# A change to a kernel

A Trainium2 kernel in raw Bass. Each change is traced through the code before it is run; then its result is given, and at the end why.

## The inputs

From the reference program:

~~~python
kernel_name = 'mk_early_fusion_d1_tok_img1024_r4_a06761'
~~~

The reference program's inputs, by name, type and shape:

~~~text
x: float32 [16, 3, 96, 96]
txt: float32 [16, 77, 256]
L0_tok_ln1_g: float32 [768]
L0_tok_ln1_b: float32 [768]
L0_tok_W_proj: float32 [768, 256]
L0_tok_b_proj: float32 [256]
L0_tok_ln2_g: float32 [256]
L0_tok_ln2_b: float32 [256]
L0_tok_cls_token: float32 [1, 1, 256]
L0_tok_pos_emb: float32 [1, 37, 256]
L0_attn_w_attn: float32 [768, 256]
L0_attn_w_proj: float32 [256, 256]
L0_ffn_gate_w: float32 [256, 8]
L0_ffn_w1: float32 [8, 256, 1024]
L0_ffn_b1: float32 [8, 1024]
L0_ffn_w2: float32 [8, 1024, 256]
L0_ffn_b2: float32 [8, 256]
~~~

## The kernel

This version passes the check below. Parts that the changes do not touch are left out, as marked.

~~~python
from contextlib import ExitStack
import concourse.bass as bass
from concourse import mybir
ALU = mybir.AluOpType
ACT = mybir.ActivationFunctionType
AX = mybir.AxisListType
F32 = mybir.dt.float32
BF16 = mybir.dt.bfloat16
I32 = mybir.dt.int32
U32 = mybir.dt.uint32
LN_EPS = 1e-5
MASKED = -1e30
def loop_by(unroll, eng, count, step):
    rest = count % unroll
    for n in range(unroll + rest):
        step(n, n % unroll)
    with eng.Fori(1, count // unroll) as i:
        for n in range(rest, rest + unroll):
            step(unroll * i + n, n % unroll)
def fusion_program(nc, x, txt, ln1_g, ln1_b, w_patch, b_patch, ln2_g, ln2_b, cls_token, pos_emb,
                   w_attn, w_proj, gate_w, w1, b1, w2, b2, out):
    B, C, HH, _ = x.shape
    S, E = txt.shape[1:]
    PS = 16
    G = HH // PS
    T = 1 + G * G + S
    R = B * G
    PD = C * PS * PS
    PC = PD // 128
    EC = E // 128
    H, DK = 16, E // 16
    X, _, F = w1.shape
    FC = F // 128
    SLOT = 128
    NBLK = (B * T + X * (SLOT - 1)) // SLOT
    NBLK += NBLK % 2
    NFULL = -(-B * T // SLOT)
    RES = E
    NOBODY = 1 << 20
    RING = 4
    PIECES = 3
    HG = 4
    NG = H // HG
    token_rows = nc.dram_tensor("token_rows", [B * T, 2 * E], F32)
    patch_rows = nc.dram_tensor("patch_rows", [G, R, E], F32)
    out_rows = out.rearrange("b t d -> (b t) d")
    with ExitStack() as ctx:
        def sb(name, shape, dt=F32):
            return ctx.enter_context(nc.sbuf_tensor(name, shape, dt))
        def sem(name):
            return ctx.enter_context(nc.semaphore(name))
# ... lines 52 to 57 left out
        def carver(room):
            taken = [0]
            def carve(width):
                taken[0] += width
                assert taken[0] <= room.shape[1]
                return room[:, taken[0] - width:taken[0]]
            return carve
# ... lines 65 to 71 left out
        WORK = 7184
# ... lines 73 to 94 left out
        in_slot = carve(B * SLOT // 2).bitcast(BF16).rearrange("p (b s) -> p b s", b=B)[0:T]
# ... lines 96 to 111 left out
        before = sb("before", [T, T], BF16)
        ones_bf = sb("ones_bf", [T, T], BF16)
# ... lines 114 to 131 left out
        logits = sb("logits", [T, B, X])
        lmax = sb("lmax", [T, B])
        lexp = sb("lexp", [T, B, X])
        lsum = sb("lsum", [T, B])
        lkey = sb("lkey", [T, B, X])
        lfirst = sb("lfirst", [T, B])
        chosen = sb("chosen", [T, B, X])
        chosen_bf = sb("chosen_bf", [T, B, X], BF16)
        expert_no = sb("expert_no", [T, X])
        filled = sb("filled", [T, NFULL])
        many = sb("many", [T, X, NFULL])
        count = sb("count", [T, X])
        nblk = sb("nblk", [T, X])
        blk_end = sb("blk_end", [T, X])
        start = sb("start", [T, X])
        slot_of = sb("slot_of", [T, B, X])
# ... lines 148 to 150 left out
        slot_f = sb("slot_f", [T, 2, B])
        slot_no = sb("slot_no", [T, SLOT])
        blk_no = sb("blk_no", [T, NBLK])
        in_blk = sb("in_blk", [T, B, NBLK], BF16)
        tags = sb("tags", [T, B, 2 + PIECES], BF16)
        weight = sb("weight", [T, B])
# ... lines 157 to 160 left out
        slot_weight = sb("slot_weight", [SLOT, NBLK])
        blk_cmp = sb("blk_cmp", [1, NBLK, X])
        blk_ex_f = sb("blk_ex_f", [1, NBLK])
        blk_ex = sb("blk_ex", [1, NBLK], I32)
        ones_f = sb("ones_f", [T, X])
        bank = [ctx.enter_context(nc.psum_tensor(f"bank{i}", [128, 512], F32)) for i in range(8)]
# ... lines 167 to 178 left out
        ld_b2 = sem("ld_b2")
# ... lines 180 to 233 left out
        logit_ps = sem("logit_ps")
        logit_kept = sem("logit_kept")
        r_chain = sem("r_chain")
        l_shifted = sem("l_shifted")
        l_exp = sem("l_exp")
        chosen_done = sem("chosen_done")
        rank_ps = sem("rank_ps")
        tokens_tagged = sem("tokens_tagged")
        weights_tagged = sem("weights_tagged")
        tokens_ps = sem("tokens_ps")
        weights_ps = sem("weights_ps")
        from_row_done = sem("from_row_done")
        to_row_done = sem("to_row_done")
        blk_ex_done = sem("blk_ex_done")
# ... lines 248 to 256 left out
        PATCH_LOADS = 16 * (3 * (PC // C) + 1)
        def attention_steps(eng, step):
            for s in range(4):
                step(s, s % 2)
            with eng.Fori(2, B // 2 - 1) as i:
                step(2 * i, 0)
                step(2 * i + 1, 1)
            for s in range(B - 2, B + 3):
                step(s, s % 2)
        def entry(n):
            return n if not isinstance(n, int) or 0 <= n < B else None
        def early(index, least):
            return isinstance(index, int) and index < least
        block = ctx.enter_context(nc.Block())
        @block.sync
        def _(sp):
# ... lines 273 to 276 left out
            sp.wait_ge(cls_done, 1)
            sp.dma_start(rows[0:1, :, :], cls_pos[:, 0:1, :].to_broadcast([1, B, E])).then_inc(ld_txt, 16)
            for w in range(G + 1):
                if w < G:
# ... lines 281 to 291 left out
            def keep(b, par):
                sp.wait_ge(x2n_ready, b + 1)
                sp.dma_start(token_rows[bass.ds(b * T, T), :], x2[:, par, :]).then_inc(st_x2[par], 16)
# ... lines 295 to 299 left out
            sp.wait_ge(proj_ps, B)
            sp.dma_start(b2_bc, b2.partition_broadcast(128)).then_inc(ld_b2, 16)
        @block.gpsimd
        def _(pool):
            pool.memset(ident[:, :], 0.0).then_inc(pool_chain, 1)
            pool.memset(ident_bf[:, :], 0.0).then_inc(pool_chain, 1)
            pool.memset(mask_bf[:, :, :], 0.0).then_inc(pool_chain, 1)
            pool.memset(before[:, :], 1.0).then_inc(pool_chain, 1)
            pool.memset(ones_bf[:, :], 1.0).then_inc(pool_const, 1)
            pool.memset(ones_f[:, :], 1.0)
            pool.memset(ones_row, 1.0).then_inc(pool_const, 1)
            pool.memset(minus_half[:, :], -0.5)
            pool.memset(eps[:, :], LN_EPS).then_inc(pool_const, 1)
            pool.memset(head_of[:, :], 1.0).then_inc(pool_chain, 1)
            pool.wait_ge(pool_chain, 5)
            pool.affine_select(out=ident[:, :], in_=ident[:, :], compare_op=ALU.not_equal, fill=1.0,
# ... lines 316 to 327 left out
            pool.iota(expert_no[:, :], pattern=[[1, X]], base=0, channel_multiplier=0,
                      allow_small_or_imprecise_dtypes=True).then_inc(pool_const, 1)
            pool.iota(filled[:, :], pattern=[[SLOT, NFULL]], base=0, channel_multiplier=0,
                      allow_small_or_imprecise_dtypes=True).then_inc(pool_const, 1)
            pool.iota(blk_no[:, :], pattern=[[1, NBLK]], base=0, channel_multiplier=0,
                      allow_small_or_imprecise_dtypes=True).then_inc(pool_const, 1)
            pool.iota(slot_no[:, :], pattern=[[1, SLOT]], base=0, channel_multiplier=0,
                      allow_small_or_imprecise_dtypes=True).then_inc(pool_const, 1)
            pool.iota(tags[:, :, 0], pattern=[[1, B]], base=1, channel_multiplier=0,
                      allow_small_or_imprecise_dtypes=True).then_inc(pool_const, 1)
            pool.iota(tags[:, :, 1], pattern=[[0, B]], base=0, channel_multiplier=1,
                      allow_small_or_imprecise_dtypes=True).then_inc(pool_const, 1)
            def rstd(mv, rs, chain, base):
                n, m, _ = mv.shape
                pool.tensor_tensor(rs[:, :, 1], mv[:, :, 1], eps[0:n, 0:m], ALU.add).then_inc(chain, 1)
                pool.wait_ge(chain, base + 1)
                pool.tensor_tensor(rs[:, :, 0], rs[:, :, 1], minus_half[0:n, 0:m], ALU.pow).then_inc(chain, 1)
                pool.wait_ge(chain, base + 2)
                return pool.tensor_tensor(rs[:, :, 1], mv[:, :, 0], rs[:, :, 0], ALU.mult)
            def proj_scale(w):
                z = pz[:, w % 2, :]
                pool.wait_ge(pz_normed, w + 1)
                pool.tensor_tensor(z, z, ln2_g_bc, ALU.mult).then_inc(pz_scaled, 1)
                pool.wait_ge(pz_scaled, w + 1)
                pool.tensor_tensor(z, z, pos_bc[:, w, :], ALU.add).then_inc(pz_done, 1)
            def patch_rstd(w):
                pool.wait_ge(px_stats, w + 1)
                rstd(pmv[:, w:w + 1, :], prs[:, w:w + 1, :], px_pool, 2 * w).then_inc(px_rstd, 1)
# ... lines 356 to 374 left out
            def ln1_rstd(n):
                g = slice(LN1_GROUPS[n].start, LN1_GROUPS[n].stop)
                pool.wait_ge(ln1_stats, n + 1)
                rstd(mv1[:, g, :], rs1[:, g, :], ln1_pool, 3 * n).then_inc(ln1_pool, 1)
                pool.wait_ge(ln1_pool, 3 * n + 3)
            def normalise(n, par):
                pool.tensor_tensor(xn[:, par, :], rows[:, n, :],
                                   rs1[:, n, 0:1].to_broadcast([T, E]), ALU.mult).then_inc(xn_scaled, 1)
                pool.wait_ge(xn_scaled, n + 1)
                pool.tensor_tensor(xn[:, par, :], xn[:, par, :],
                                   rs1[:, n, 1:2].to_broadcast([T, E]), ALU.subtract).then_inc(xn_ready, 1)
            ln1_rstd(0)
            normalise(0, 0)
            normalise(1, 1)
            ln1_rstd(1)
            def attention(s, par):
                ahead, b = entry(s + 2), entry(s - 2)
                if ahead is not None:
                    pool.wait_ge(xnT_ps, s + 1)
                    normalise(ahead, par)
                if b is not None:
                    pool.wait_ge(ln2_stats, b + 1)
                    rstd(mv2[:, par:par + 1, :], rs2[:, par:par + 1, :], ln2_pool, 4 * b).then_inc(ln2_pool, 1)
                    pool.wait_ge(ln2_pool, 4 * b + 3)
                    if not early(b, 2):
                        pool.wait_ge(x2T_ps, b - 1)
                    pool.tensor_tensor(x2[:, par, 0:E], x2[:, par, RES:RES + E],
                                       rs2[:, par, 0:1].to_broadcast([T, E]), ALU.mult).then_inc(ln2_pool, 1)
                    pool.wait_ge(ln2_pool, 4 * b + 4)
                    pool.tensor_tensor(x2[:, par, 0:E], x2[:, par, 0:E],
                                       rs2[:, par, 1:2].to_broadcast([T, E]), ALU.subtract).then_inc(x2n_ready, 1)
            attention_steps(pool, attention)
            last_row = pool.to_reg(B * T - 1)
            def load_block(k):
                if k >= RING:
                    pool.wait_ge(blk_done, k - RING + 1)
                pool.indirect_dma_start(
                    out=blk_in[:, k % RING, :], out_offset=None, in_=token_rows[:, :],
                    in_offset=bass.IndirectOffsetOnAxis(ap=from_row[:, k:k + 1].bitcast(U32), axis=0))\
                    .then_inc(ld_blk[k % RING], 16)
            def store_block(k):
                pool.wait_ge(blk_done, k + 1)
                pool.indirect_dma_start(
                    out=out_rows, out_offset=bass.IndirectOffsetOnAxis(ap=to_row[:, k:k + 1].bitcast(U32), axis=0),
                    in_=blk_out[:, k % 2, :], in_offset=None,
                    bounds_check=last_row, oob_is_err=False).then_inc(st_out[k % 2], 16)
# ... lines 421 to 433 left out
        def _(act):
# ... lines 435 to 456 left out
            def patch_evict(w, par):
                act.wait_ge(px_T, w + 1)
                if not early(w, 2):
                    act.wait_ge(pz_ps, w - 1)
                for c in range(PC):
                    src = bank[2 * par + c // 3][:, (c % 3) * R:(c % 3 + 1) * R]
                    ins = act.activation(pxT[:, par, c, :], src, ACT.Identity,
                                         bias=pg[:, 1, c // 2, c % 2:c % 2 + 1],
                                         scale=pg[:, 0, c // 2, c % 2:c % 2 + 1])
                ins.then_inc(px_Tcopied, 1)
# ... lines 467 to 476 left out
            def copy_xnT(n, par):
                act.wait_ge(xnT_ps, n + 1)
                if not early(n, 2):
                    act.wait_ge(v_ps, n - 1)
                act.activation(xnT[:, par, :, :], bank[7][:, 0:EC * T].rearrange("p (k t) -> p k t", k=EC),
                               ACT.Copy).then_inc(xnT_copied, 1)
            copy_xnT(0, 0)
            def attention(s, par):
                n, f, e, b, r = entry(s + 1), entry(s), entry(s - 1), entry(s - 2), entry(s - 3)
                A, BB = bank[0], bank[1]
                def copy_pT(g):
                    act.wait_ge(pT_ps, NG * b + g + 1)
                    if g == 0 and not early(b, 1):
                        act.wait_ge(pv_ps, b)
                    act.activation(probsT[:, HG * g:HG * (g + 1), :],
                                   bank[6 + g % 2][0:T, 0:HG * T].rearrange("p (h t) -> p h t", h=HG),
                                   ACT.Copy).then_inc(pT_copied, 1)
                def exponentiate(g):
                    act.wait_ge(shifted, NG * e + g + 1)
                    p = probs[:, 1 - par, HG * g:HG * (g + 1), :]
                    act.activation(p, p, ACT.Exp, scale=float(DK) ** -0.5).then_inc(exp_done, 1)
                if b is not None:
                    copy_pT(0)
                    copy_pT(1)
                if f is not None:
                    act.wait_ge(qk_ps, f + 1)
                    if not early(f, 1):
                        act.wait_ge(scores_ps, NG * f)
                    act.activation(qT[:, :, :], A[:, 0:EC * T].rearrange("p (k t) -> p k t", k=EC),
                                   ACT.Copy).then_inc(q_copied, 1)
                if b is not None:
                    copy_pT(2)
                    copy_pT(3)
                if e is not None:
                    exponentiate(0)
                    exponentiate(1)
                if n is not None:
                    copy_xnT(n, 1 - par)
                if r is not None:
                    act.wait_ge(x2T_ps, r + 1)
                    if not early(r, 1):
                        act.wait_ge(logit_ps, r)
                    act.activation(x2T[:, :, :], A[:, 0:EC * T].rearrange("p (k t) -> p k t", k=EC),
                                   ACT.Copy).then_inc(x2T_copied, 1)
                if f is not None:
                    act.wait_ge(v_ps, f + 1)
                    if not early(f, 2):
                        act.wait_ge(pv_ps, f - 1)
                    act.activation(v_aug[:, par, :, 0:DK],
                                   BB[0:T, 0:E].rearrange("p (h d) -> p h d", h=H), ACT.Copy)\
                       .then_inc(v_copied, 1)
                if e is not None:
                    exponentiate(2)
                if b is not None:
                    act.wait_ge(oT_ps, b + 1)
                    if not early(b, 1):
                        act.wait_ge(proj_ps, b)
                    act.activation(oT[:, :, :], BB[:, 0:EC * T].rearrange("p (k t) -> p k t", k=EC),
                                   ACT.Copy).then_inc(oT_copied, 1)
                if e is not None:
                    exponentiate(3)
            attention_steps(act, attention)
            act.wait_ge(l_shifted, 1)
            act.activation(lexp[:, :, :], lexp[:, :, :], ACT.Exp).then_inc(l_exp, 1)
            act.wait_ge(blk_ex_done, 1)
            def expert(k, par):
                e = act.value_load(blk_ex[0:1, bass.ds(k, 1)], min_val=0, max_val=X - 1)
                for c in range(FC):
                    if c % 4 == 0:
                        act.wait_ge(hid_ps, 2 * k + c // 4 + 1)
                        if not early(k, 2):
                            act.wait_ge(y_ps, k - 1)
                    ins = act.activation(actT[:, par, c, :],
                                         bank[2 * par + c // 4][:, c % 4 * 128:(c % 4 + 1) * 128],
                                         ACT.Gelu, bias=b1T[:, bass.ds(e * FC + c, 1)])
                    if c % 4 == 3:
                        ins.then_inc(gelu_done, 1)
            loop_by(2, act, NBLK, expert)
        @block.tensor
        def _(pe):
            pe.wait_ge(pool_const, 7)
            def patch_T(w, par):
                pe.wait_ge(px_norm, w + 1)
                if not early(w, 2):
                    pe.wait_ge(px_Tcopied, w - 1)
                for c in range(PC):
                    ins = pe.transpose(bank[2 * par + c // 3][:, (c % 3) * R:(c % 3 + 1) * R],
                                       pxn[:, par, c * 128:(c + 1) * 128], ident[0:R, 0:R])
                ins.then_inc(px_T, 1)
            def patch_mm(w, par):
                pe.wait_ge(px_Tcopied, w + 1)
                if not early(w, 2):
                    pe.wait_ge(pz_normed, w - 1)
                pe.matmul(bank[4 + par][0:R, 0:E], ones_row, b_patch_sb, start=True, stop=False)
                for c in range(PC):
                    ins = pe.matmul(bank[4 + par][0:R, 0:E], pxT[:, par, c, :], w_patch_sb[:, c, :],
                                    start=False, stop=(c == PC - 1))
                ins.then_inc(pz_ps, 1)
# ... lines 575 to 597 left out
            def norm_T(n, par):
                pe.wait_ge(xn_ready, n + 1)
                for k in range(EC):
                    ins = pe.transpose(bank[7][:, k * T:(k + 1) * T], xn[:, par, k * 128:(k + 1) * 128],
                                       ident[0:T, 0:T])
                ins.then_inc(xnT_ps, 1)
            norm_T(0, 0)
            pe.wait_ge(px_Tcopied, G)
            pe.wait_ge(pz_normed, G)
            def attention(s, par):
                n, f, b, r = entry(s + 1), entry(s), entry(s - 2), entry(s - 3)
                A, BB = bank[0], bank[1]
                def probs_T(g):
                    pe.wait_ge(exp_done, NG * b + g + 1)
                    if g >= 2:
                        pe.wait_ge(pT_copied, NG * b + g - 1)
                    elif g == 1 and f is not None:
                        pe.wait_ge(xnT_copied, f + 1)
                    elif g == 0 and not early(b, 1):
                        pe.wait_ge(o_done, b)
                    for j in range(HG):
                        ins = pe.transpose(bank[6 + g % 2][0:T, j * T:(j + 1) * T],
                                           probs[:, par, HG * g + j, :], ident[0:T, 0:T])
                    ins.then_inc(pT_ps, 1)
                def weighted_v(g):
                    for h in range(HG * g, HG * (g + 1)):
                        ins = pe.matmul(bank[6][0:T, h * (DK + 1):(h + 1) * (DK + 1)], probsT[:, h, :],
                                        v_aug[:, par, h, :], start=True, stop=True)
                    if g == NG - 1:
                        ins.then_inc(pv_ps, 1)
                def mask(g):
                    if not early(f, 1):
                        pe.wait_ge(shifted, NG * (f - 1) + g + 1)
                    pe.matmul(bank[2 + g][0:T, 0:HG * T], ident_bf[:, :],
                              mask_bf[:, :, :].rearrange("p h t -> p (h t)"), start=True, stop=False)
                def scores(g):
                    c, h = HG * g // (H // EC), HG * g % (H // EC)
                    pe.matmul(bank[2 + g][0:T, 0:HG * T], qT[:, c, :],
                              k_heads[:, c, h:h + HG, :].rearrange("p h t -> p (h t)"),
                              start=False, stop=True).then_inc(scores_ps, 1)
                if b is not None:
                    probs_T(0)
# ... lines 640 to 654 left out
                if f is not None:
# ... lines 656 to 659 left out
                    if not early(f, 4):
                        pe.wait_ge(logit_kept, f - 3)
                    for k in range(EC):
                        ins = pe.matmul(BB[0:T, 0:E], xnT[:, par, k, :], w_attnT[:, k, 2 * E:3 * E],
# ... lines 664 to 698 left out
                if b is not None:
# ... lines 700 to 702 left out
                    else:
                        pe.wait_ge(resid_done, b)
                        pe.wait_ge(logit_kept, b - 1)
                    for k in range(EC):
                        ins = pe.transpose(BB[:, k * T:(k + 1) * T], o_sb[:, k * 128:(k + 1) * 128],
# ... lines 708 to 713 left out
                if r is not None:
                    pe.wait_ge(x2T_copied, r + 1)
                    if b is None:
                        pe.wait_ge(logit_kept, r)
                        pe.wait_ge(resid_done, B)
                    for k in range(EC):
# ... lines 720 to 722 left out
                if b is not None:
                    for k in range(EC):
                        ins = pe.matmul(BB[0:T, 0:E], oT[:, k, :], w_projT[:, k, :],
                                        start=(k == 0), stop=(k == EC - 1))
                    ins.then_inc(proj_ps, 1)
            attention_steps(pe, attention)
            pe.wait_ge(chosen_done, 1)
            picks = chosen_bf[:, :, :].rearrange("p b x -> p (b x)")
            pe.matmul(bank[0][0:T, 0:B * X], before[:, :], picks, start=True, stop=False)
            for d in range(1, B):
                ins = pe.matmul(bank[0][0:T, d * X:B * X], ones_bf[:, :], picks[:, 0:(B - d) * X],
                                start=False, stop=(d == B - 1))
            pe.matmul(bank[1][0:T, 0:B * X], ones_bf[:, :], picks, start=True, stop=True).then_inc(rank_ps, 1)
            def tell(out, first, last):
                for b in range(B):
                    ins = pe.matmul(out, in_slot[:, b, :], tagged[:, b, first:last, :].rearrange("p f k -> p (f k)"),
                                    start=(b == 0), stop=(b == B - 1))
                return ins
            pe.wait_ge(tokens_tagged, 1)
            tell(bank[2][:, 0:2 * NBLK], 0, 2).then_inc(tokens_ps, 1)
            pe.wait_ge(weights_tagged, 1)
            tell(bank[3][:, 0:PIECES * NBLK], 2, 2 + PIECES).then_inc(weights_ps, 1)
            pe.wait_ge(blk_ex_done, 1)
            for e in range(X):
                pe.wait_ge(ld_w[e], 32)
            def block_T(k, slot):
                pe.wait_ge(ld_blk[slot], 16 // RING * (k - slot) + 16)
                if not early(k, 1):
                    pe.wait_ge(blkT_copied, k)
                for c in range(EC):
                    ins = pe.transpose(bank[6][:, c * 128:(c + 1) * 128],
                                       blk_in[:, slot, c * 128:(c + 1) * 128], ident[:, :])
                ins.then_inc(blkT_ps, 1)
# ... lines 756 to 768 left out
            def down(k, par):
                e = pe.value_load(blk_ex[0:1, bass.ds(k, 1)], min_val=0, max_val=X - 1)
                if not early(k, 2):
                    pe.wait_ge(y_biased, k - 1)
                for c in range(FC):
                    if c % 4 == 0:
                        pe.wait_ge(gelu_done, 2 * k + c // 4 + 1)
                    ins = pe.matmul(bank[4 + par][:, 0:E], actT[:, par, c, :], w2_sb[:, bass.ds(e, 1), c, :],
                                    start=(c == 0), stop=(c == FC - 1))
                ins.then_inc(y_ps, 1)
            def turn(k, slot, more=True):
                par = slot % 2
                hidden(k + 1, 1 - par)
                if more:
                    block_T(k + 2, (slot + 2) % RING)
                down(k, par)
# ... lines 785 to 791 left out
        def _(dve):
            patches = px.rearrange("r c (p w q) -> r c w p q", p=PS, w=G)
            def patch_stats(w):
                for c in range(C):
                    if w == 0:
                        dve.wait_ge(ld_x[c], 16)
                    ins = dve.bn_stats(px_six[:, w, c, :], patches[:, c, w])
                ins.then_inc(p_chain, 1)
                dve.wait_ge(p_chain, w + 1)
                dve.bn_aggr(pmv[:, w, :], px_six[:, w, :, :]).then_inc(px_stats, 1)
            def patch_norm(w):
                dve.wait_ge(px_rstd, w + 1)
                if w >= 2:
                    dve.wait_ge(px_T, w - 1)
                dve.tensor_scalar(pxn[:, w % 2, :].rearrange("r (c p q) -> r c p q", c=C, p=PS),
                                  patches[:, :, w], prs[:, w, 0:1], prs[:, w, 1:2],
                                  ALU.mult, ALU.subtract).then_inc(px_norm, 1)
            def proj_stats(w):
                dve.wait_ge(pz_ps, w + 1)
                dve.bn_stats(pz_six[:, w, :], bank[4 + w % 2][0:R, 0:E]).then_inc(pz_chain, 1)
                dve.wait_ge(pz_chain, w + 1)
                dve.bn_aggr(zmv[:, w, :], pz_six[:, w, :]).then_inc(pz_stats, 1)
            def proj_norm(w):
                dve.wait_ge(pz_rstd, w + 1)
                if w >= 2:
                    dve.wait_ge(st_patch[w % 2], 16 * (w // 2))
                dve.tensor_scalar(pz[:, w % 2, :], bank[4 + w % 2][0:R, 0:E], zrs[:, w, 0:1], zrs[:, w, 1:2],
                                  ALU.mult, ALU.subtract).then_inc(pz_normed, 1)
            patch_stats(0)
            for w in range(G + 2):
# ... lines 822 to 837 left out
                    ins = dve.bn_stats(six1[:, b, :], rows[:, b, :])
                ins.then_inc(ln1_chain, 1)
                dve.wait_ge(ln1_chain, n + 1)
                for b in entries:
                    ins = dve.bn_aggr(mv1[:, b, :], six1[:, b, :])
                ins.then_inc(ln1_stats, 1)
            dve.wait_ge(pool_const, 14)
            def attention(s, par):
                f, b, r = entry(s), entry(s - 2), entry(s - 3)
                A, BB = bank[0], bank[1]
                if f is not None:
                    dve.wait_ge(q_copied, f + 1)
                    if not early(f, 1):
                        dve.wait_ge(scores_ps, NG * f)
                    for c in range(EC):
                        k_c = A[:, (EC + c) * T:(EC + c + 1) * T]
                        ins = dve.tensor_tensor(k_heads[:, c, :, :], k_c.unsqueeze(1).to_broadcast([128, H // EC, T]),
                                                head_of[:, :].unsqueeze(2).to_broadcast([128, H // EC, T]), ALU.mult)
                    ins.then_inc(k_copied, 1)
                def largest(g):
                    dve.wait_ge(scores_ps, NG * f + g + 1)
                    dve.tensor_reduce(smax[:, par, HG * g:HG * (g + 1)],
                                      bank[2 + g][0:T, 0:HG * T].rearrange("p (h t) -> p h t", h=HG),
                                      AX.X, ALU.max).then_inc(max_done, 1)
                def subtract_largest(g):
                    heads = slice(HG * g, HG * (g + 1))
                    dve.wait_ge(max_done, NG * f + g + 1)
                    if g == 0 and not early(f, 2):
                        dve.wait_ge(pT_ps, NG * (f - 1))
                    dve.tensor_tensor(probs[:, par, heads, :],
                                      bank[2 + g][0:T, 0:HG * T].rearrange("p (h t) -> p h t", h=HG),
                                      smax[:, par, heads].unsqueeze(2).to_broadcast([T, HG, T]),
                                      ALU.subtract).then_inc(shifted, 1)
                if f is not None:
                    largest(0)
                    largest(1)
                    subtract_largest(0)
                if b is not None:
                    ov = bank[6][0:T, 0:H * (DK + 1)].rearrange("p (h d) -> p h d", h=H)
                    dve.wait_ge(pv_ps, b + 1)
                    dve.reciprocal(rsum[:, :], ov[:, :, DK]).then_inc(rsum_done, 1)
                    dve.wait_ge(rsum_done, b + 1)
                    if not early(b, 1):
                        dve.wait_ge(oT_ps, b)
                    dve.tensor_tensor(o_sb.rearrange("p (h d) -> p h d", h=H), ov[:, :, 0:DK],
                                      rsum[:, :].unsqueeze(2).to_broadcast([T, H, DK]), ALU.mult)\
                       .then_inc(o_done, 1)
                if f is not None:
                    largest(2)
                    subtract_largest(1)
                    largest(3)
                    subtract_largest(2)
                    subtract_largest(3)
                if b is not None:
                    res = x2[:, par, RES:RES + E]
                    dve.wait_ge(proj_ps, b + 1)
                    if not early(b, 2):
                        dve.wait_ge(st_x2[par], 8 * (b - par))
                    dve.tensor_tensor(res, BB[0:T, 0:E], rows[:, b, :], ALU.add).then_inc(resid_done, 1)
                    dve.wait_ge(resid_done, b + 1)
                    dve.bn_stats(six2[:, par, :], res).then_inc(ln2_chain, 1)
                    dve.wait_ge(ln2_chain, b + 1)
                if r is not None:
                    dve.wait_ge(logit_ps, r + 1)
                    dve.tensor_copy(logits[:, r, :], BB[0:T, E:E + X]).then_inc(logit_kept, 1)
                if b is not None:
                    dve.bn_aggr(mv2[:, par, :], six2[:, par, :]).then_inc(ln2_stats, 1)
            attention_steps(dve, attention)
            steps = [0]
            def then(ins):
                steps[0] += 1
                ins.then_inc(r_chain, 1)
                dve.wait_ge(r_chain, steps[0])
            over_x = lambda v: v.unsqueeze(2).to_broadcast([T, B, X])
            over_b = lambda v: v.unsqueeze(1).to_broadcast([T, B, X])
            dve.wait_ge(logit_kept, B)
            then(dve.tensor_reduce(lmax[:, :], logits[:, :, :], AX.X, ALU.max))
            dve.tensor_tensor(lexp[:, :, :], logits[:, :, :], over_x(lmax[:, :]), ALU.subtract)\
               .then_inc(l_shifted, 1)
            then(dve.tensor_tensor(lkey[:, :, :], logits[:, :, :], over_x(lmax[:, :]), ALU.is_equal))
            then(dve.scalar_tensor_tensor(out=lkey[:, :, :], in0=lkey[:, :, :], scalar=float(-X),
                                          in1=over_b(expert_no[:, :]), op0=ALU.mult, op1=ALU.add))
            then(dve.tensor_reduce(lfirst[:, :], lkey[:, :, :], AX.X, ALU.min))
            then(dve.tensor_tensor(chosen[:, :, :], lkey[:, :, :], over_x(lfirst[:, :]), ALU.is_equal))
            dve.tensor_copy(chosen_bf[:, :, :], chosen[:, :, :]).then_inc(chosen_done, 1)
            dve.wait_ge(rank_ps, 1)
            then(dve.tensor_reduce(count[:, :], bank[1][0:T, 0:B * X].rearrange("p (b x) -> p x b", b=B),
                                   AX.X, ALU.add))
            then(dve.tensor_tensor(many[:, :, :], count[:, :].unsqueeze(2).to_broadcast([T, X, NFULL]),
                                   filled[:, :].unsqueeze(1).to_broadcast([T, X, NFULL]), ALU.is_gt))
            then(dve.tensor_reduce(nblk[:, :], many[:, :, :], AX.X, ALU.add))
            then(dve.tensor_tensor_scan(blk_end[:, :], ones_f[:, :], nblk[:, :], 0.0, ALU.mult, ALU.add))
            then(dve.tensor_tensor(start[:, :], blk_end[:, :], nblk[:, :], ALU.subtract))
            then(dve.tensor_scalar(start[:, :], start[:, :], float(SLOT), None, ALU.mult))
            then(dve.tensor_tensor(slot_of[:, :, :], bank[0][0:T, 0:B * X].rearrange("p (b x) -> p b x", b=B),
                                   over_b(start[:, :]), ALU.add))
            then(dve.tensor_tensor(slot_of[:, :, :], slot_of[:, :, :], chosen[:, :, :], ALU.mult))
            then(dve.tensor_reduce(pos_f[:, :], slot_of[:, :, :], AX.X, ALU.add))
            then(dve.tensor_copy(pos[:, :], pos_f[:, :]))
            dve.tensor_scalar(slot_i[:, 0, :], pos[:, :], SLOT - 1, None, ALU.bitwise_and)
            then(dve.tensor_scalar(slot_i[:, 1, :], pos[:, :], SLOT.bit_length() - 1, None, ALU.arith_shift_right))
            then(dve.tensor_copy(slot_f[:, :, :], slot_i[:, :, :]))
            then(dve.tensor_tensor(in_blk[:, :, :], slot_f[:, 1, :].unsqueeze(2).to_broadcast([T, B, NBLK]),
                                   blk_no[:, :].unsqueeze(1).to_broadcast([T, B, NBLK]), ALU.is_equal))
            def tag(first, last):
                shape = [T, B, last - first, NBLK]
                return dve.tensor_tensor(tagged[:, :, first:last, :], in_blk[:, :, :].unsqueeze(2).to_broadcast(shape),
                                         tags[:, :, first:last].unsqueeze(3).to_broadcast(shape), ALU.mult)
            tag(0, 2)
            dve.tensor_tensor(in_slot[:, :, :], slot_f[:, 0, :].unsqueeze(2).to_broadcast([T, B, SLOT]),
                              slot_no[:, :].unsqueeze(1).to_broadcast([T, B, SLOT]), ALU.is_equal)\
               .then_inc(tokens_tagged, 1)
            dve.wait_ge(l_exp, 1)
            then(dve.tensor_reduce(lsum[:, :], lexp[:, :, :], AX.X, ALU.add))
            then(dve.reciprocal(weight[:, :], lsum[:, :]))
            for n in range(PIECES):
                then(dve.tensor_copy(tags[:, :, 2 + n], weight[:, :]))
                if n < PIECES - 1:
                    then(dve.tensor_tensor(weight[:, :], weight[:, :], tags[:, :, 2 + n], ALU.subtract))
            tag(2, 2 + PIECES).then_inc(weights_tagged, 1)
            dve.wait_ge(tokens_ps, 1)
            then(dve.tensor_copy(token_of[:, :], bank[2][:, 0:NBLK]))
            then(dve.scalar_tensor_tensor(out=token_of[:, :], in0=token_of[:, :], scalar=float(T),
                                          in1=bank[2][:, NBLK:2 * NBLK], op0=ALU.mult, op1=ALU.add))
            dve.tensor_scalar(from_row[:, :], token_of[:, :], float(-T), 0.0, ALU.add, ALU.max)\
               .then_inc(from_row_done, 1)
            then(dve.tensor_scalar(vacant[:, :], token_of[:, :], float(T), float(NOBODY), ALU.is_lt, ALU.mult))
            then(dve.tensor_tensor(vacant[:, :], vacant[:, :], token_of[:, :], ALU.add))
            dve.tensor_scalar(to_row[:, :], vacant[:, :], float(-T), None, ALU.add).then_inc(to_row_done, 1)
            then(dve.tensor_tensor(blk_cmp[:, :, :], blk_no[0:1, :].unsqueeze(2).to_broadcast([1, NBLK, X]),
                                   blk_end[0:1, :].unsqueeze(1).to_broadcast([1, NBLK, X]), ALU.is_ge))
            then(dve.tensor_reduce(blk_ex_f[:, :], blk_cmp[:, :, :], AX.X, ALU.add))
            dve.tensor_scalar(blk_ex[:, :], blk_ex_f[:, :], float(X - 1), None, ALU.min).then_inc(blk_ex_done, 1)
            dve.wait_ge(weights_ps, 1)
            then(dve.tensor_reduce(slot_weight[:, :],
                                   bank[3][:, 0:PIECES * NBLK].rearrange("p (n k) -> p k n", n=PIECES),
                                   AX.X, ALU.add))
            dve.wait_ge(blk_ex_done, 1)
            dve.wait_ge(ld_b2, 16)
            def copy_block(k, par):
                dve.wait_ge(blkT_ps, k + 1)
                if not early(k, 2):
                    dve.wait_ge(hid_ps, 2 * (k - 1))
                dve.tensor_copy(blkT[:, par, :, :], bank[6][:, 0:E].rearrange("p (c t) -> p c t", c=EC))\
                   .then_inc(blkT_copied, 1)
            def copy_w1(k, par):
                e = dve.value_load(blk_ex[0:1, bass.ds(k, 1)], min_val=0, max_val=X - 1)
                if not early(k, 2):
                    dve.wait_ge(hid_ps, 2 * (k - 1))
                dve.tensor_copy(w1_now[:, par], w1_sb[:, e]).then_inc(w1_copied, 1)
            def finish_block(k, slot):
# ... lines 989 to 992 left out
                if not early(k, 2):
                    dve.wait_ge(st_out[par], 8 * (k - par))
                dve.tensor_tensor(y, bank[4 + par][:, 0:E], b2_bc[:, e, :], ALU.add).then_inc(y_biased, 1)
                dve.wait_ge(y_biased, k + 1)
                dve.wait_ge(ld_blk[slot], 16 // RING * (k - slot) + 16)
                dve.scalar_tensor_tensor(out=y, in0=y, scalar=slot_weight[:, bass.ds(k, 1)],
                                         in1=blk_in[:, slot, RES:RES + E], op0=ALU.mult, op1=ALU.add)\
                   .then_inc(blk_done, 1)
            def turn(k, slot, more=True):
                if more:
                    copy_w1(k + 2, slot % 2)
                    copy_block(k + 2, slot % 2)
                finish_block(k, slot)
            for e in range(X):
                dve.wait_ge(ld_w[e], 32)
            copy_w1(0, 0)
            copy_block(0, 0)
            copy_w1(1, 1)
            copy_block(1, 1)
            loop_by(RING, dve, NBLK - 2, turn)
            turn(NBLK - 2, (NBLK - 2) % RING, more=False)
            finish_block(NBLK - 1, (NBLK - 1) % RING)
_INS = ["x", "txt", "L0_tok_ln1_g", "L0_tok_ln1_b", "L0_tok_W_proj", "L0_tok_b_proj", "L0_tok_ln2_g",
        "L0_tok_ln2_b", "L0_tok_cls_token", "L0_tok_pos_emb", "L0_attn_w_attn", "L0_attn_w_proj",
        "L0_ffn_gate_w", "L0_ffn_w1", "L0_ffn_b1", "L0_ffn_w2", "L0_ffn_b2"]
def kernel(**inputs):
# ... lines 1019 to 1024 left out
    for name in _INS:
        a = _np.ascontiguousarray(inputs[name])
        arrays[f"in_{name}_dram"] = a
        args.append(nc.dram_tensor(f"in_{name}_dram", a.shape, _mybir.dt.from_np(a.dtype),
# ... lines 1029 to 1032 left out
    args.append(nc.dram_tensor("out_0_dram", shape, _mybir.dt.float32, kind="ExternalOutput").ap())
# ... lines 1034 to 1037 left out
~~~

## The check

Each version is built for the chip and then run in the instruction-level simulator with its race detector on. The run must end, and the outputs must be finite and agree with the reference within bounds. A version can fail by a data race, a semaphore race, a deadlock, NaN or inf, wrong values, a read of memory that it has not written, or a refusal by the build. The simulator fills memory that was never written with NaN and refuses most reads of bytes that still belong to an earlier tile.

## Change 1, to the kernel above

~~~diff
--- before.py
+++ after.py
@@ -237,6 +237,7 @@
         l_shifted = sem("l_shifted")
         l_exp = sem("l_exp")
         chosen_done = sem("chosen_done")
+        early_ranks_ps = sem("early_ranks_ps")
         rank_ps = sem("rank_ps")
         tokens_tagged = sem("tokens_tagged")
         weights_tagged = sem("weights_tagged")
@@ -306,6 +307,7 @@
             pool.memset(mask_bf[:, :, :], 0.0).then_inc(pool_chain, 1)
             pool.memset(before[:, :], 1.0).then_inc(pool_chain, 1)
             pool.memset(ones_bf[:, :], 1.0).then_inc(pool_const, 1)
+            pool.memset(chosen_bf[:, :, :], 0.0)
             pool.memset(ones_f[:, :], 1.0)
             pool.memset(ones_row, 1.0).then_inc(pool_const, 1)
             pool.memset(minus_half[:, :], -0.5)
@@ -536,8 +538,9 @@
                 if e is not None:
                     exponentiate(3)
             attention_steps(act, attention)
-            act.wait_ge(l_shifted, 1)
-            act.activation(lexp[:, :, :], lexp[:, :, :], ACT.Exp).then_inc(l_exp, 1)
+            for n, part in enumerate((slice(0, B - 1), slice(B - 1, B))):
+                act.wait_ge(l_shifted, n + 1)
+                act.activation(lexp[:, part, :], lexp[:, part, :], ACT.Exp).then_inc(l_exp, 1)
             act.wait_ge(blk_ex_done, 1)
             def expert(k, par):
                 e = act.value_load(blk_ex[0:1, bass.ds(k, 1)], min_val=0, max_val=X - 1)
@@ -604,9 +607,20 @@
             norm_T(0, 0)
             pe.wait_ge(px_Tcopied, G)
             pe.wait_ge(pz_normed, G)
+            picks = chosen_bf[:, :, :].rearrange("p b x -> p (b x)")
+            def early_ranks():
+                pe.wait_ge(chosen_done, 1)
+                pe.matmul(bank[4][0:T, 0:B * X], before[:, :], picks, start=True, stop=False)
+                for d in range(1, B):
+                    pe.matmul(bank[4][0:T, d * X:B * X], ones_bf[:, :], picks[:, 0:(B - d) * X],
+                              start=False, stop=False)
+                pe.matmul(bank[5][0:T, 0:B * X], ones_bf[:, :], picks, start=True, stop=False)\
+                  .then_inc(early_ranks_ps, 1)
             def attention(s, par):
                 n, f, b, r = entry(s + 1), entry(s), entry(s - 2), entry(s - 3)
                 A, BB = bank[0], bank[1]
+                if isinstance(r, int) and r == B - 1:
+                    early_ranks()
                 def probs_T(g):
                     pe.wait_ge(exp_done, NG * b + g + 1)
                     if g >= 2:
@@ -726,19 +740,17 @@
                                         start=(k == 0), stop=(k == EC - 1))
                     ins.then_inc(proj_ps, 1)
             attention_steps(pe, attention)
-            pe.wait_ge(chosen_done, 1)
-            picks = chosen_bf[:, :, :].rearrange("p b x -> p (b x)")
-            pe.matmul(bank[0][0:T, 0:B * X], before[:, :], picks, start=True, stop=False)
-            for d in range(1, B):
-                ins = pe.matmul(bank[0][0:T, d * X:B * X], ones_bf[:, :], picks[:, 0:(B - d) * X],
-                                start=False, stop=(d == B - 1))
-            pe.matmul(bank[1][0:T, 0:B * X], ones_bf[:, :], picks, start=True, stop=True).then_inc(rank_ps, 1)
+            pe.wait_ge(chosen_done, 2)
+            last = slice((B - 1) * X, B * X)
+            pe.matmul(bank[4][0:T, last], before[:, :], picks[:, last], start=False, stop=True)
+            pe.matmul(bank[5][0:T, last], ones_bf[:, :], picks[:, last], start=False, stop=True).then_inc(rank_ps, 1)
             def tell(out, first, last):
                 for b in range(B):
+                    if first == 0 and b % (B // 2) == 0:
+                        pe.wait_ge(tokens_tagged, 2 * b // B + 1)
                     ins = pe.matmul(out, in_slot[:, b, :], tagged[:, b, first:last, :].rearrange("p f k -> p (f k)"),
                                     start=(b == 0), stop=(b == B - 1))
                 return ins
-            pe.wait_ge(tokens_tagged, 1)
             tell(bank[2][:, 0:2 * NBLK], 0, 2).then_inc(tokens_ps, 1)
             pe.wait_ge(weights_tagged, 1)
             tell(bank[3][:, 0:PIECES * NBLK], 2, 2 + PIECES).then_inc(weights_ps, 1)
@@ -841,6 +853,27 @@
                 for b in entries:
                     ins = dve.bn_aggr(mv1[:, b, :], six1[:, b, :])
                 ins.then_inc(ln1_stats, 1)
+            steps = [0]
+            def then(ins):
+                steps[0] += 1
+                ins.then_inc(r_chain, 1)
+                dve.wait_ge(r_chain, steps[0])
+            def choose(first, last):
+                n = last - first
+                over_x = lmax[:, first:last].unsqueeze(2).to_broadcast([T, n, X])
+                lg, key, pick = logits[:, first:last, :], lkey[:, first:last, :], chosen[:, first:last, :]
+                then(dve.tensor_reduce(lmax[:, first:last], lg, AX.X, ALU.max))
+                dve.tensor_tensor(lexp[:, first:last, :], lg, over_x, ALU.subtract).then_inc(l_shifted, 1)
+                then(dve.tensor_tensor(key, lg, over_x, ALU.is_equal))
+                then(dve.scalar_tensor_tensor(out=key, in0=key, scalar=float(-X),
+                                              in1=expert_no[:, :].unsqueeze(1).to_broadcast([T, n, X]),
+                                              op0=ALU.mult, op1=ALU.add))
+                then(dve.tensor_reduce(lfirst[:, first:last], key, AX.X, ALU.min))
+                then(dve.tensor_tensor(pick, key, lfirst[:, first:last].unsqueeze(2).to_broadcast([T, n, X]),
+                                       ALU.is_equal))
+                if first:
+                    dve.wait_ge(early_ranks_ps, 1)
+                dve.tensor_copy(chosen_bf[:, first:last, :], pick).then_inc(chosen_done, 1)
             dve.wait_ge(pool_const, 14)
             def attention(s, par):
                 f, b, r = entry(s), entry(s - 2), entry(s - 3)
@@ -898,39 +931,34 @@
                     dve.bn_stats(six2[:, par, :], res).then_inc(ln2_chain, 1)
                     dve.wait_ge(ln2_chain, b + 1)
                 if r is not None:
+                    if isinstance(r, int) and r == B - 1:
+                        dve.wait_ge(logit_kept, B - 1)
+                        choose(0, B - 1)
                     dve.wait_ge(logit_ps, r + 1)
                     dve.tensor_copy(logits[:, r, :], BB[0:T, E:E + X]).then_inc(logit_kept, 1)
                 if b is not None:
                     dve.bn_aggr(mv2[:, par, :], six2[:, par, :]).then_inc(ln2_stats, 1)
             attention_steps(dve, attention)
-            steps = [0]
-            def then(ins):
-                steps[0] += 1
-                ins.then_inc(r_chain, 1)
-                dve.wait_ge(r_chain, steps[0])
-            over_x = lambda v: v.unsqueeze(2).to_broadcast([T, B, X])
-            over_b = lambda v: v.unsqueeze(1).to_broadcast([T, B, X])
-            dve.wait_ge(logit_kept, B)
-            then(dve.tensor_reduce(lmax[:, :], logits[:, :, :], AX.X, ALU.max))
-            dve.tensor_tensor(lexp[:, :, :], logits[:, :, :], over_x(lmax[:, :]), ALU.subtract)\
-               .then_inc(l_shifted, 1)
-            then(dve.tensor_tensor(lkey[:, :, :], logits[:, :, :], over_x(lmax[:, :]), ALU.is_equal))
-            then(dve.scalar_tensor_tensor(out=lkey[:, :, :], in0=lkey[:, :, :], scalar=float(-X),
-                                          in1=over_b(expert_no[:, :]), op0=ALU.mult, op1=ALU.add))
-            then(dve.tensor_reduce(lfirst[:, :], lkey[:, :, :], AX.X, ALU.min))
-            then(dve.tensor_tensor(chosen[:, :, :], lkey[:, :, :], over_x(lfirst[:, :]), ALU.is_equal))
-            dve.tensor_copy(chosen_bf[:, :, :], chosen[:, :, :]).then_inc(chosen_done, 1)
+            choose(B - 1, B)
+            dve.wait_ge(l_exp, 2)
+            then(dve.tensor_reduce(lsum[:, :], lexp[:, :, :], AX.X, ALU.add))
+            then(dve.reciprocal(weight[:, :], lsum[:, :]))
+            for n in range(PIECES):
+                then(dve.tensor_copy(tags[:, :, 2 + n], weight[:, :]))
+                if n < PIECES - 1:
+                    then(dve.tensor_tensor(weight[:, :], weight[:, :], tags[:, :, 2 + n], ALU.subtract))
             dve.wait_ge(rank_ps, 1)
-            then(dve.tensor_reduce(count[:, :], bank[1][0:T, 0:B * X].rearrange("p (b x) -> p x b", b=B),
+            then(dve.tensor_reduce(count[:, :], bank[5][0:T, 0:B * X].rearrange("p (b x) -> p x b", b=B),
                                    AX.X, ALU.add))
             then(dve.tensor_tensor(many[:, :, :], count[:, :].unsqueeze(2).to_broadcast([T, X, NFULL]),
                                    filled[:, :].unsqueeze(1).to_broadcast([T, X, NFULL]), ALU.is_gt))
             then(dve.tensor_reduce(nblk[:, :], many[:, :, :], AX.X, ALU.add))
             then(dve.tensor_tensor_scan(blk_end[:, :], ones_f[:, :], nblk[:, :], 0.0, ALU.mult, ALU.add))
             then(dve.tensor_tensor(start[:, :], blk_end[:, :], nblk[:, :], ALU.subtract))
-            then(dve.tensor_scalar(start[:, :], start[:, :], float(SLOT), None, ALU.mult))
-            then(dve.tensor_tensor(slot_of[:, :, :], bank[0][0:T, 0:B * X].rearrange("p (b x) -> p b x", b=B),
-                                   over_b(start[:, :]), ALU.add))
+            then(dve.scalar_tensor_tensor(out=slot_of[:, :, :], in0=start[:, :].unsqueeze(1).to_broadcast([T, B, X]),
+                                          scalar=float(SLOT),
+                                          in1=bank[4][0:T, 0:B * X].rearrange("p (b x) -> p b x", b=B),
+                                          op0=ALU.mult, op1=ALU.add))
             then(dve.tensor_tensor(slot_of[:, :, :], slot_of[:, :, :], chosen[:, :, :], ALU.mult))
             then(dve.tensor_reduce(pos_f[:, :], slot_of[:, :, :], AX.X, ALU.add))
             then(dve.tensor_copy(pos[:, :], pos_f[:, :]))
@@ -944,36 +972,27 @@
                 return dve.tensor_tensor(tagged[:, :, first:last, :], in_blk[:, :, :].unsqueeze(2).to_broadcast(shape),
                                          tags[:, :, first:last].unsqueeze(3).to_broadcast(shape), ALU.mult)
             tag(0, 2)
-            dve.tensor_tensor(in_slot[:, :, :], slot_f[:, 0, :].unsqueeze(2).to_broadcast([T, B, SLOT]),
-                              slot_no[:, :].unsqueeze(1).to_broadcast([T, B, SLOT]), ALU.is_equal)\
-               .then_inc(tokens_tagged, 1)
-            dve.wait_ge(l_exp, 1)
-            then(dve.tensor_reduce(lsum[:, :], lexp[:, :, :], AX.X, ALU.add))
-            then(dve.reciprocal(weight[:, :], lsum[:, :]))
-            for n in range(PIECES):
-                then(dve.tensor_copy(tags[:, :, 2 + n], weight[:, :]))
-                if n < PIECES - 1:
-                    then(dve.tensor_tensor(weight[:, :], weight[:, :], tags[:, :, 2 + n], ALU.subtract))
-            tag(2, 2 + PIECES).then_inc(weights_tagged, 1)
+            for half in range(2):
+                n = B // 2
+                part = slice(half * n, (half + 1) * n)
+                dve.tensor_tensor(in_slot[:, part, :], slot_f[:, 0, part].unsqueeze(2).to_broadcast([T, n, SLOT]),
+                                  slot_no[:, :].unsqueeze(1).to_broadcast([T, n, SLOT]), ALU.is_equal)\
+                   .then_inc(tokens_tagged, 1)
+            then(dve.tensor_tensor(blk_cmp[:, :, :], blk_no[0:1, :].unsqueeze(2).to_broadcast([1, NBLK, X]),
+                                   blk_end[0:1, :].unsqueeze(1).to_broadcast([1, NBLK, X]), ALU.is_ge))
+            then(dve.tensor_reduce(blk_ex_f[:, :], blk_cmp[:, :, :], AX.X, ALU.add))
+            dve.tensor_scalar(blk_ex[:, :], blk_ex_f[:, :], float(X - 1), None, ALU.min).then_inc(blk_ex_done, 1)
             dve.wait_ge(tokens_ps, 1)
             then(dve.tensor_copy(token_of[:, :], bank[2][:, 0:NBLK]))
             then(dve.scalar_tensor_tensor(out=token_of[:, :], in0=token_of[:, :], scalar=float(T),
                                           in1=bank[2][:, NBLK:2 * NBLK], op0=ALU.mult, op1=ALU.add))
             dve.tensor_scalar(from_row[:, :], token_of[:, :], float(-T), 0.0, ALU.add, ALU.max)\
                .then_inc(from_row_done, 1)
+            tag(2, 2 + PIECES).then_inc(weights_tagged, 1)
             then(dve.tensor_scalar(vacant[:, :], token_of[:, :], float(T), float(NOBODY), ALU.is_lt, ALU.mult))
             then(dve.tensor_tensor(vacant[:, :], vacant[:, :], token_of[:, :], ALU.add))
             dve.tensor_scalar(to_row[:, :], vacant[:, :], float(-T), None, ALU.add).then_inc(to_row_done, 1)
-            then(dve.tensor_tensor(blk_cmp[:, :, :], blk_no[0:1, :].unsqueeze(2).to_broadcast([1, NBLK, X]),
-                                   blk_end[0:1, :].unsqueeze(1).to_broadcast([1, NBLK, X]), ALU.is_ge))
-            then(dve.tensor_reduce(blk_ex_f[:, :], blk_cmp[:, :, :], AX.X, ALU.add))
-            dve.tensor_scalar(blk_ex[:, :], blk_ex_f[:, :], float(X - 1), None, ALU.min).then_inc(blk_ex_done, 1)
-            dve.wait_ge(weights_ps, 1)
-            then(dve.tensor_reduce(slot_weight[:, :],
-                                   bank[3][:, 0:PIECES * NBLK].rearrange("p (n k) -> p k n", n=PIECES),
-                                   AX.X, ALU.add))
             dve.wait_ge(blk_ex_done, 1)
-            dve.wait_ge(ld_b2, 16)
             def copy_block(k, par):
                 dve.wait_ge(blkT_ps, k + 1)
                 if not early(k, 2):
@@ -1007,6 +1026,11 @@
                 dve.wait_ge(ld_w[e], 32)
             copy_w1(0, 0)
             copy_block(0, 0)
+            dve.wait_ge(weights_ps, 1)
+            then(dve.tensor_reduce(slot_weight[:, :],
+                                   bank[3][:, 0:PIECES * NBLK].rearrange("p (n k) -> p k n", n=PIECES),
+                                   AX.X, ALU.add))
+            dve.wait_ge(ld_b2, 16)
             copy_w1(1, 1)
             copy_block(1, 1)
             loop_by(RING, dve, NBLK - 2, turn)
~~~

### Trace

1. The diff, hunk by hunk.
 - A new semaphore `early_ranks_ps`.
 - Pool: a memset of `chosen_bf` to zero, with no increment of its own.
 - Act: one Exp over `lexp` becomes two, over entries 0..B-2 and B-1, on `l_shifted` 1 and 2, each raising `l_exp`.
 - PE: `early_ranks()` writes banks 4 and 5 at the start of the step with `r == B - 1`. After the loop, only the last entry's columns are added. `tell` waits on `tokens_tagged` 1 and 2.
 - DVE: `choose(first, last)` is called as `choose(0, B - 1)` inside the last step and as `choose(B - 1, B)` after the loop. The old block, with its `dve.wait_ge(logit_kept, B)`, is gone.
 - DVE: the weight pieces move earlier, `start*SLOT` is fused into `slot_of`, `in_slot` is written in halves, and `blk_cmp`/`blk_ex` move up. The `slot_weight` reduce and the `ld_b2` wait move below `copy_block(0, 0)`.

2. Memset of `chosen_bf`. Does it land before its first reader or writer? It is followed on Pool by `pool.memset(ones_row, 1.0).then_inc(pool_const, 1)`, and DVE passes `dve.wait_ge(pool_const, 14)` before attention. DVE writes `chosen_bf` much later. PE reads it only after `chosen_done`, which DVE raises after that wait. The last entry's zeros therefore exist under that name before `early_ranks`. Closed by the `pool_const` wait.

3. Are banks 4 and 5 free in `early_ranks`? They are score banks `bank[2 + g]` for g = 2, 3. The call needs s - 3 = B - 1, so s = B + 2, the last trip of `range(B - 2, B + 3)`. There `f = entry(B + 2)` is None, and the last scores were at s = B - 1. DVE's last reads of these banks are `subtract_largest(2)` and `(3)`, which raise `shifted` to 4B. Act's exponentiate waits on those counts, and PE's `probs_T` waits on `exp_done` up to 4B at s = B + 1. The readers are finished, so there is no bank conflict.

4. Does PE hang on `chosen_done` at s = B + 2? DVE's own step B + 2 has f and b None. It waits on `logit_kept` B - 1, whose last increment is at its step B + 1, and runs `choose(0, B - 1)`. With `first == 0` the `early_ranks_ps` wait is skipped. `chosen_done` becomes 1, PE goes on to the logits of entry B - 1, and DVE then waits for `logit_ps` B. There is no cycle. Part of the PE step is left out, but its printed waits on `logit_kept` r and `resid_done` B are already reached.

5. Rank arithmetic. The first matmul in bank 4 has `start=True` over all B*X columns. The d matmuls add picks of earlier entries at column offset d*X, so the last entry's columns already hold the totals of entries 0..B-2, plus `before` times zero. The closing matmul adds `before` times the last picks with `start=False`. PSUM bits for those columns were set by the opening matmul, so it accumulates, as the Trainium skill's PSUM page states for a matmul without `first_mm`. Bank 5 likewise gains the last entry's counts. Values agree with the old form.

6. Does DVE overwrite picks while PE still reads them? `choose(B - 1, B)` has `if first: dve.wait_ge(early_ranks_ps, 1)` before its copy into `chosen_bf`. That increment sits on the last early matmul, and the tensor engine page says matmuls complete in program order. Ordered.

7. First instruction of each `choose` call: who wrote its `logits`, and what orders the read? For `choose(0, B - 1)` the columns 0..B-2 are covered by `dve.wait_ge(logit_kept, B - 1)` just before it. For `choose(B - 1, B)` the column is B - 1. Its writer is the final DVE instruction of step B + 2: `dve.tensor_copy(logits[:, r, :], BB[0:T, E:E + X]).then_inc(logit_kept, 1)`, taking `logit_kept` to B. After it, `if b is not None` is false, since b = entry(B) is None, so no instruction and no wait follows in the step. `attention_steps` returns, the `def`s are only Python, and the next queue entry is `then(dve.tensor_reduce(lmax[:, first:last], lg, AX.X, ALU.max))`, reading `logits[:, B - 1:B, :]`.

8. Does any wait stand between the two? `then` waits on `r_chain` only after its instruction. The `r_chain` waits of the first `choose` precede the copy. `dve.wait_ge(logit_ps, r + 1)` is before the copy and concerns PE. The only wait that proved this copy complete ahead of the first reduce, `dve.wait_ge(logit_kept, B)`, was in the removed block. So a write and a read of the same X columns are adjacent on DVE with nothing ordering them. The Trainium skill's VectorE page warns that the pipeline drain does not make a same-engine read-after-write safe, and that the tail of a tile just written is read stale. That finding stands. The following `tensor_tensor` into `lexp` reads the same column after an `r_chain` wait, whose increment comes from the reduce, a later instruction; only the reduce itself is bare.

9. Remaining places. `lexp` halves: each subtract raises `l_shifted`, each Exp raises `l_exp`, and DVE waits for 2. `tags` pieces are written through `then` before `tag(2, 2 + PIECES)` reads them. `tell`: `2 * b // B + 1` gives 1 at b = 0 and 2 at b = B/2, matching the two halves, and `tag(0, 2)` is issued ahead of both. The fused `slot_of` has one PSUM tensor input (bank 4) and one SBUF broadcast, which is legal.

10. Reuse of banks 4 and 5 by `down`: PE waits for `blk_ex_done`, which DVE raises after the `count` and `slot_of` reads have passed their `then` waits. Closed. `slot_weight`: PE issues the weights `tell` before `block_T`, and `weights_tagged` is raised before DVE's `copy_block(0, 0)`. No deadlock, and the reduce is waited for before `finish_block`.

11. Weighing: one fault is found, the unguarded read of `logits[:, B - 1, :]` by the first reduce of `choose(B - 1, B)`. It is present on every schedule, because the two instructions are always neighbours. Whether stale or right bytes are read, the race detector would meet an unordered write and read first. The forecast is a data race.

Verdict before the run: it fails with a data race (chance of passing: 6 in 100).

### Result

The version failed with a data race.

~~~text
RaceCondition: Single-core race (core 0)
READ(logits) without proper synchronization with prior op WRITE(logits) which is DVE instruction #344, but this READ is only synchronized with DVE instructions through #343.
Prior Instruction I-3722 : DVE TensorCopy wait:S[logit_ps]>=16 out=[dt.float32@logits_set+120:[[128, 114], [1, 8]]] in=[dt.float32@bank1_set+256:[[512, 114], [1, 8]]]  update:S[logit_kept]++1
Current Instruction I-3723 : DVE TensorReduce out=[dt.float32@lmax_set+15:[[16, 114], [1, 1]]] in=[dt.float32@logits_set+120:[[128, 114], [8, 1], [1, 8]]] op=AluOpType.max axis=AxisListType.X  update:S[r_chain]++1
~~~

## Trying a fix

Step 8 found this fault. I-3722 is the TensorCopy into `logits` column B - 1 (`logits_set+120`), raising `logit_kept`; I-3723 is the first reduce of `choose(B - 1, B)`. The read covers DVE only through #343, the copy being #344. A completion wait for `logit_kept` B must stand between them.

~~~diff
--- before.py
+++ after.py
@@ -940,4 +940,5 @@
                     dve.bn_aggr(mv2[:, par, :], six2[:, par, :]).then_inc(ln2_stats, 1)
             attention_steps(dve, attention)
+            dve.wait_ge(logit_kept, B)
             choose(B - 1, B)
             dve.wait_ge(l_exp, 2)
~~~

The copy is the increment that takes `logit_kept` to B, and it is already issued, so the wait orders the reduce without a deadlock; `choose(0, B - 1)` already has its own wait. The remaining risk is a hidden fault: `copy_w1(0, 0)` now precedes the `weights_ps` wait, and `w1_now` is placed in left-out lines, so it could share bytes with `tagged` or `in_slot`. The other moved reads and bank reuses appear ordered, so a pass is likely. Chance of passing: 88 in 100.

The patched version passed the check.

The pass confirms that the added wait closes the reported race and that no further fault showed in the check; the patched version was not run on a chip. The patch cures the fault and adds no order beyond it, since the reduce needs the copy finished. The early `choose(0, B - 1)` and the rest of the change stay. The doubt about `w1_now` sharing bytes rested on left-out lines, and the run reported no such conflict.

## Why change 1 failed

The deciding rule is on the Trainium skill's VectorE page: the drain does not make a same-engine read-after-write safe without a semaphore. Before the change, `dve.wait_ge(logit_kept, B)` ahead of the first reduce protected these lines. A run on a chip could read stale bytes too: the page reports stale reads measured on trn2 between two consecutive DVE ops, though this pair was not run.

The trace in hindsight. The forecast was right, by the right cause. Steps 7 and 8 decided it, and they hold. Step 4 rested partly on left-out PE lines, and said so; step 10's order of the weights `tell` before `block_T` on PE stands in printed lines except the first `block_T` call, which is left out. The patched version passed with one added line, so the check found no fault in the places that steps 3, 5, 6, 9 and 10 weighed, among them the reuse of banks 4 and 5, the accumulation and the `tell` halves. That settles nothing about the chip.

To carry over. When a DVE computation is split so that part of it runs earlier, check that each part still has a wait on the completion of its own last input, even where the writer is the instruction just before it on the same engine.
